# A change to a kernel

A Trainium2 kernel in raw Bass. Each change is traced through the code before it is run; then its result is given, and at the end why.

## The inputs

From the reference program:

~~~python
kernel_name = 'mk_conv_seq_d1_conv_nchw256_3f3193'
_drawn_inputs = setup_inputs
def setup_inputs(seed: int = 0):
    np.random.seed(seed)
    _w = jnp.asarray
    def _rec_inputs():
        import jax
        import jax.numpy as jnp
        _gk = jax.random.key(seed)
        x = -0.0002023 + 1 * jax.random.normal(jax.random.fold_in(_gk, 1), (32, 256, 28, 28), jnp.float32)
        return x
    x = _rec_inputs()
    def _L0_conv_setup():
        import jax, jax.numpy as jnp
        import numpy as np
        KH = KW = 9
        PAD = KH // 2
        NUM_LEVELS = 2
        ANG_LEVELS = 6
        FACBASE = 2
        NBINS = NUM_LEVELS * ANG_LEVELS
        BH, BW = (4, 3)
        EPS = 1e-05
        DN = ('NCHW', 'OIHW', 'NCHW')
        def _logpolar_masks():
            masks = np.zeros((NBINS, 1, KH, KW), np.float32)
            cy, cx = (KH // 2, KW // 2)
            two_pi = 2.0 * np.pi
            for i in range(KH):
                for j in range(KW):
                    dy, dx = (i - cy, j - cx)
                    r = np.hypot(dy, dx)
                    if r < 1.0:
                        continue
                    lev = int(np.floor(np.log(r) / np.log(FACBASE)))
                    lev = min(max(lev, 0), NUM_LEVELS - 1)
                    th = np.arctan2(dy, dx) % two_pi
                    ang = min(int(th / (two_pi / ANG_LEVELS)), ANG_LEVELS - 1)
                    masks[lev * ANG_LEVELS + ang, 0, i, j] = 1.0
            cnt = masks.sum(axis=(1, 2, 3), keepdims=True)
            return masks / np.maximum(cnt, 1.0)
        _MASKS = _logpolar_masks()
        def log_pooling(x):
            B, C, H, W = x.shape
            k = jnp.asarray(_MASKS, dtype=x.dtype)
            y = jax.lax.conv_general_dilated(x.reshape(B * C, 1, H, W), k, (1, 1), [(PAD, PAD), (PAD, PAD)], dimension_numbers=DN)
            y = y.reshape(B, C, BH, BW, H, W)
            y = y.transpose(0, 1, 4, 2, 5, 3)
            return y.reshape(B, C, BH * H, BW * W)
        key = jax.random.key(seed)
        ks = jax.random.split(key, 4)
        B, C, H, W = (32, 256, 28, 28)
        return {'x': jax.random.normal(ks[0], (B, C, H, W), jnp.float32), 'w_conv1': jax.random.normal(ks[1], (C, C, BH, BW), jnp.float32) * 0.02, 'w_center': jax.random.normal(ks[2], (C, C, 1, 1), jnp.float32) * 0.05, 'b_center': jax.random.normal(ks[3], (C,), jnp.float32) * 0.01, 'gamma': jnp.ones((C,), jnp.float32), 'beta': jnp.zeros((C,), jnp.float32)}
    _L0_conv_all = _L0_conv_setup()
    _L0_conv_in = {k: v for k, v in _L0_conv_all.items() if k in ('w_conv1', 'w_center', 'b_center', 'gamma', 'beta', )}
    del _L0_conv_all
    return {
        "x": x,
        "L0_conv_w_conv1": _L0_conv_in["w_conv1"],
        "L0_conv_w_center": _L0_conv_in["w_center"],
        "L0_conv_b_center": _L0_conv_in["b_center"],
        "L0_conv_gamma": _L0_conv_in["gamma"],
        "L0_conv_beta": _L0_conv_in["beta"],
    }
def setup_inputs(seed=0):
    import zlib
    import numpy as np
    out = dict(_drawn_inputs(seed))
    spreads = {'L0_conv_gamma': (1.0, 0.2), 'L0_conv_beta': (0.0, 0.1)}
    factors = {}
    for name, (base, spread) in spreads.items():
        noise = np.random.default_rng([zlib.crc32(name.encode()), seed]).standard_normal(out[name].shape)
        drawn = base * np.exp(spread * noise) if base else spread * noise
        out[name] = jnp.asarray(drawn.astype(out[name].dtype))
    for name, factor in factors.items():
        out[name] = (out[name] * factor).astype(out[name].dtype)
    return out
~~~

## The kernel

This version passes the check below. Parts that the changes do not touch are left out, as marked.

~~~python
from contextlib import ExitStack
import concourse.bass as bass
import numpy as np
from concourse import mybir
def conv_bn_relu_program(nc, x, x_wide, w_raw, w_side, b_center, gamma, beta, out, y_dram):
    F32 = mybir.dt.float32
    F32R = mybir.dt.float32r
    ALU = mybir.AluOpType
    ACT = mybir.ActivationFunctionType
    AXIS_X = mybir.AxisListType.X
    IMAGES, P, CH, W, H = x.shape
    EDGE, RIM = 2, 4
    TALL_PITCH = H + 2 * RIM
    CHANNELS = P * CH
    HW = H * W
    U = W // 2
    HALF = U * H
    EPS = 1e-5
    SHORTER = HALF - U
    TALL = H + 2
    RAW_A, RAW_C, RAW_D, RAW_F, RAW_MID, RAW_OUTER = 0, 1, 2, 3, 4, 7
    RAW = 13
    TAP_M1, TAP_M2, TAP_C, TAP_D, TAP_F, TAP_A, TAP_OUTER = 0, 3, 6, 7, 8, 9, 10
    TAPS = 16
    INNER_TAPS = TAP_OUTER
    GROUPS = [(TAP_M1, TAP_C, None, 0.25), (TAP_C, TAP_D, RAW_C, 1.0), (TAP_D, TAP_F, RAW_D, 0.5),
# ... lines 27 to 29 left out
    M_GROUP, INNER_GROUPS, FIRST_OUTER_GROUP = 1, 5, 6
    PAIRS = 3
    PAIR_PLACES = [[(1, 0), (0, 0)], [(1, 0), (0, 0)], [(0, 2), (0, 0)]]
    PAIR_SHAPE = [(U - 1, H), (U - 1, H), (U, H - 2)]
    HALF_PLANE = (U - 1) * H
    assert HALF_PLANE == U * (H - 2)
    PAIR = 4 * HALF_PLANE
    ROW3_H, ROW3V_H = H + 4, H + 5
    EDGES = 4
    ROW3_AT, ROW3V_AT = 3, 2
    ROW2_H = ENDS_H = TALL_PITCH
    X_PAD = (W + 2) * H
    BANK = 512
    MBANK = 2 * CH
    ctx = ExitStack()
    with ctx:
        def sb(name, size, dt=F32):
            return ctx.enter_context(nc.sbuf_tensor(name, [P, size], dt))
        def sem(name):
            return ctx.enter_context(nc.semaphore(name))
        def view(buf, first, *dims):
            whole = buf[:, :]
            return bass.AP(whole.tensor, whole.offset + first, [list(whole.ap[0]), *map(list, dims)])
        start_of, end_of, used = {}, {}, [0]
        with ExitStack() as phase1:
            def reused(name, size, dt=F32):
                size = -(-size // 8) * 8
                start_of[name] = used[0]
                used[0] += size
                end_of[name] = used[0]
                return phase1.enter_context(nc.sbuf_tensor(name, [P, size], dt))
            w_stage = reused("w_stage", CH * RAW * CHANNELS)
            spare = reused("spare", 10 * CH * HW - CH * RAW * CHANNELS)
            w_first = reused("w_first", 2 * INNER_TAPS * CHANNELS, F32R)
            w_first_outer = reused("w_first_outer", 2 * (TAPS - INNER_TAPS) * CHANNELS, F32R)
            d03 = reused("d03", ROW3_H * (W + 3) + EDGES)
            row2 = reused("row2", (W + 3) * ROW2_H)
            ends = reused("ends", W * ENDS_H)
            INNER = 6 * HALF
            inner_split = reused("inner_split", 2 * INNER, F32R)
            w_inner = reused("w_inner", 2 * INNER_TAPS * CHANNELS, F32R)
            pooled_split = reused("pooled_split", PAIRS * 2 * PAIR, F32R)
            w_outer = reused("w_outer", 2 * (TAPS - INNER_TAPS) * CHANNELS, F32R)
        PLACE = CH * HW
        PART = 16 * PLACE
# ... lines 75 to 77 left out
        def reused_view(first, *dims):
            if first < PART:
                return view(phase2, first, *dims)
            return view(phase2_rest, first - PART, *dims)
# ... lines 82 to 85 left out
        INNER_LOW = start_of["inner_split"] + INNER
        POOLED_LOW = start_of["pooled_split"] + PAIR
        def row3(first, *dims):
            return view(d03, ROW3_AT + first, *dims)
        def row3v(first, *dims):
            return reused_view(start_of["pooled_split"] + ROW3V_AT + first, *dims)
        def d_edges():
            return view(d03, 0, (TALL, 2 * U), (TALL - 1, 2))
        def row3v_edges():
            return row3v(-ROW3V_AT, (ROW3V_H, W + 3), (1, EDGES))
        def w_part(c, lo, tap):
            if tap < INNER_TAPS:
                return (w_first, w_inner)[c], (lo * INNER_TAPS + tap) * CHANNELS
            return (w_first_outer, w_outer)[c], (lo * (TAPS - INNER_TAPS) + tap - INNER_TAPS) * CHANNELS
        def w_sums(c, first, n):
            return view((y_stage, spare)[c], first * CHANNELS, (1, n * CHANNELS))
        SIDES = 3
        ALL_LO = len(GROUPS) + INNER_GROUPS
        def outer_weights(g):
            a, b = (t - INNER_TAPS for t in GROUPS[g][:2])
            n = (1, (b - a) * CHANNELS)
            return (view(w_outer, a * CHANNELS, n),
                    view(w_outer, (TAPS - INNER_TAPS + a) * CHANNELS, n),
                    view(spare, (6 + a) * CHANNELS, n))
        def first_middle(m, first, *dims):
            return view(spare, 12 * CHANNELS + m * CH * HW + first, *dims)
        LAST = IMAGES - 1
        PLACES = used[0] // PLACE
        SLOTS = 1 + PLACES // 2
        assert IMAGES % SLOTS == 0
        ROUNDS = IMAGES // SLOTS
        def places_within(name):
            return end_of[name] // PLACE
        AFTER_STAGE = places_within("spare")
        AFTER_FIRST_INNER = places_within("w_first")
        AFTER_FIRST = places_within("w_first_outer")
        AFTER_SUMS = places_within("ends")
        AFTER_INNER = places_within("w_inner")
        AFTER_PAIR = (start_of["pooled_split"] + 2 * 2 * PAIR) // PLACE
        ALL_PLACES = 2 * (SLOTS - 1)
        def tail_image(round_, d):
            turn = SLOTS * round_ + d
            return {0: LAST, 1: LAST - 1, LAST: 0}.get(turn, turn - 1)
        def y_place(image, first, *dims):
            if isinstance(image, int) and image == LAST - 1:
                return view(phase2, first, *dims)
            return view(y_stage, first, *dims)
        def y_slot(d):
            return y_stage[:, :] if d == 0 else reused_view(2 * (d - 1) * PLACE, (1, PLACE))
        def x_slot(d, o):
            if d == 0:
                return view(x_pad, o * X_PAD + 2 * H, (1, HW))
            return reused_view((2 * d - 1) * PLACE + o * HW, (1, HW))
        def x_slot_whole(d):
            if d == 0:
                return view(x_pad, 2 * H, (X_PAD, CH), (1, HW))
            return reused_view((2 * d - 1) * PLACE, (HW, CH), (1, HW))
# ... lines 143 to 154 left out
        bn_scale = sb("bn_scale", CH)
        bn_shift = sb("bn_shift", CH)
        acc = ctx.enter_context(nc.psum_tensor("acc", [P, 8 * BANK], F32))
        params_loaded = sem("params_loaded")
        w_loaded = [[sem(f"w_loaded{c}{part}") for part in range(2)] for c in range(CH)]
        w_sides_ready = sem("w_sides_ready")
        w_sums_ready = sem("w_sums_ready")
        w_moved = sem("w_moved")
        w_hi_ready = sem("w_hi_ready")
        w_lo_ready = sem("w_lo_ready")
        w_outer_hi_ready = sem("w_outer_hi_ready")
        w_outer_begun = sem("w_outer_begun")
        w_outer_lo_ready = [sem(f"w_outer_lo_ready{k}") for k in range(2)]
        zeroed = sem("zeroed")
        warmed_up = sem("warmed_up")
        x_loaded = [sem(f"x_loaded{c}") for c in range(CH)]
        d_ready = sem("d_ready")
        v_ready = sem("v_ready")
        inner_hi_ready = sem("inner_hi_ready")
        inner_lo_ready = sem("inner_lo_ready")
        row2_begun = sem("row2_begun")
        row2_ready = sem("row2_ready")
        ends_begun = sem("ends_begun")
        sum_turns = sem("sum_turns")
        row3_ready = sem("row3_ready")
# ... lines 180 to 207 left out
        WARM_UP = 70
        KINDS = 2
        MOMENTS = KINDS * CH
        FREE = 1
        def wait_from_one(engine, semaphore, count):
            if isinstance(count, int) and count <= 0:
                return
            engine.wait_ge(semaphore, count)
        block = ctx.enter_context(nc.Block())
        ZEROED = 9
        @block.gpsimd
        def _(pool):
# ... lines 220 to 227 left out
            def add_from(image, c, buf, first_column, n_columns):
                return pool.dma_start(view(buf, 0, (1, n_columns * TALL_PITCH)),
                                      x_wide[bass.ds(image, 1), :, c, bass.ds(
                                          (first_column + EDGE) * TALL_PITCH, n_columns * TALL_PITCH)]
                                      .rearrange("n p f -> p (n f)"), accum_op=ALU.add)
            def wait_first(semaphore, count):
                pool.wait_ge(semaphore, count)
                nc.gpsimd.sem_inc(sum_turns, 1)
            def image_sums(image):
                for c in range(CH):
                    s = CH * image + c
                    wait_first(row2_begun, s + 1)
                    add_from(image, c, row2, -1, W + 3).then_inc(row2_ready, 16)
                    wait_first(ends_begun, s + 1)
                    add_from(image, c, ends, 2, W).then_inc(ends_ready, 16)
                    if isinstance(image, int) and image == 0:
                        (sum_weights, low_outer_weights)[c]()
                    if isinstance(image, int) and image == 1 and c == 0:
                        add_first_middle()
            def sum_weights():
                pool.dma_start(w_sums(1, 3, 3), w_side[:, 0, :]).then_inc(w_sides_ready, 16)
                for k in range(1, SIDES):
                    wait_first(w_sides_ready, 16 * k)
                    pool.dma_start(w_sums(1, 3, 3), w_side[:, k, :], accum_op=ALU.add).then_inc(w_sides_ready, 16)
            def low_outer_weights():
                for g in range(INNER_GROUPS, len(GROUPS)):
                    high, low, whole = outer_weights(g)
                    wait_first(w_outer_begun, g - INNER_GROUPS + 1)
                    pool.dma_start(low.bitcast(F32), whole, accum_op=ALU.add).then_inc(w_outer_lo_ready[g - INNER_GROUPS], 16)
            def add_first_middle():
                wait_first(y_ready, CH + FREE)
                wait_first(first_spread, 1)
                for m in range(2):
                    if m > 0:
                        wait_first(first_added, 16 * m)
                    pool.dma_start(y_stage[:, :], first_middle(m, 0, (1, CH * HW)), accum_op=ALU.add)\
                        .then_inc(first_added, 16)
            image_sums(0)
            image_sums(1)
            with pool.Fori(2, IMAGES) as image:
                image_sums(image)
            for round_ in range(1, ROUNDS):
                for d in range(SLOTS):
                    pool.wait_ge(stored[d], 16 * round_)
                    pool.dma_start(x_slot_whole(d), x[tail_image(round_, d)].rearrange("p c w h -> p c (w h)"))\
                        .then_inc(tail_x_loaded[d], 16)
        @block.sync
        def _(sp):
            def load_x(image, c):
                sp.dma_start(view(x_pad, c * X_PAD + 2 * H, (1, HW)),
                             x[bass.ds(image, 1), :, c].rearrange("n p w h -> p (n w h)"))\
                    .then_inc(x_loaded[c], 16)
            def load_weights(c, part):
                first, end = ((0, RAW_OUTER), (RAW_OUTER, RAW))[part]
                sp.dma_start(view(w_stage, (c * RAW + first) * CHANNELS, (1, (end - first) * CHANNELS)),
                             w_raw[:, c, first:end, :].rearrange("p k o -> p (k o)"))\
                    .then_inc(w_loaded[c][part], 16)
            def image_steps(image, first=False, last=False):
                for c in range(CH):
                    if not last:
                        sp.wait_ge(row3_ready, CH * image + c + 1)
                        sp.wait_ge(v_ready, CH * image + c + 1)
                        sp.wait_ge(ends_begun, CH * image + c + 1)
                        load_x(image + 1, c)
                    if c == 0 and not first and not last:
                        sp.wait_ge(y_ready, CH * image + FREE)
                        sp.dma_start(y_dram[bass.ds(image - 1, 1)].rearrange("n p f -> p (n f)"),
                                     y_stage[:, :]).then_inc(y_saved, 16)
            def load_tail_y(round_, d):
                sp.dma_start(y_slot(d), y_dram[tail_image(round_, d)]).then_inc(tail_loaded[d], 16)
            def load_tail_x(round_, d):
                sp.dma_start(x_slot_whole(d), x[tail_image(round_, d)].rearrange("p c w h -> p c (w h)"))\
                    .then_inc(tail_loaded[d], 16)
            def load_places(first, end):
                for k in range(max(first, 1), min(end, ALL_PLACES)):
                    (load_tail_x if k % 2 else load_tail_y)(0, 1 + k // 2)
            load_x(0, 0)
            load_weights(0, 0)
            sp.wait_ge(row2_ready, 16)
            load_weights(0, 1)
            load_x(0, 1)
            load_weights(1, 0)
            load_weights(1, 1)
            for dst, src in ((bias, b_center), (gam, gamma), (bet, beta)):
                sp.dma_start(dst[:, :], src).then_inc(params_loaded, 16)
            image_steps(0, first=True)
            sp.wait_ge(first_added, 32)
            with sp.Fori(1, LAST - 2) as image:
                image_steps(image)
            image_steps(LAST - 2)
            sp.wait_ge(w_lo_ready, ALL_LO)
            for k in range(2):
                sp.wait_ge(w_outer_lo_ready[k], 16)
            sp.wait_ge(y_saved, 16 * (LAST - 3))
            load_places(1, 2)
            image_steps(LAST - 1)
            load_places(2, 9)
            image_steps(LAST, last=True)
            sp.wait_ge(y_saved, 16 * (LAST - 1))
            load_places(9, AFTER_STAGE)
            sp.wait_ge(inner_done, CH * IMAGES - 1)
            load_places(AFTER_STAGE, AFTER_FIRST_INNER)
            sp.wait_ge(pooled_done, PAIRS * (CH * IMAGES - 1))
            load_places(AFTER_FIRST_INNER, AFTER_FIRST)
# ... lines 332 to 347 left out
        def _(act):
            def split_weights(c, groups):
                for g in groups:
                    a, b, raw, factor = GROUPS[g]
                    if raw is None:
                        act.wait_ge(w_sums_ready, c + 1)
                        source = w_sums(c, 0, b - a)
                    else:
                        act.wait_ge(w_loaded[c][raw >= RAW_OUTER], 16)
                        source = view(w_stage, (c * RAW + raw) * CHANNELS, (1, (b - a) * CHANNELS))
                    dst, at = w_part(c, 0, a)
                    nc.scalar.activation(view(dst, at, (1, (b - a) * CHANNELS)), source, ACT.Copy,
                                         scale=factor).then_inc(w_hi_ready, 1)
            def begin_outer_weights(g):
                a, b, raw, factor = GROUPS[g]
                high, low, whole = outer_weights(g)
                source = view(w_stage, (RAW + raw) * CHANNELS, (1, (b - a) * CHANNELS))
                act.wait_ge(w_loaded[1][1], 16)
                nc.scalar.activation(high, source, ACT.Copy, scale=factor).then_inc(w_outer_hi_ready, 1)
                nc.scalar.activation(whole, source, ACT.Copy, scale=factor)
                act.wait_ge(w_outer_hi_ready, g - INNER_GROUPS + 1)
                nc.scalar.activation(low, high.bitcast(F32), ACT.Copy, scale=-1.0).then_inc(w_outer_begun, 1)
            def split_inner(s):
                act.wait_ge(v_ready, s + 1)
                nc.scalar.activation(view(inner_split, 0, (1, SD)), reused_view(INNER_LOW, (1, SD)), ACT.Copy)\
                    .then_inc(inner_hi_ready, 1)
                nc.scalar.activation(view(inner_split, SD, (HALF, 2), (H, U), (1, H)),
                                     view(d03, 2, (U * TALL - 2, 2), (TALL, U), (1, H)), ACT.Copy)\
                    .then_inc(inner_hi_ready, 1)
            def begin_sum(image, c, buf, n_columns, begun):
                act.wait_ge(x_loaded[c], 16 * (image + 1))
                nc.scalar.activation(view(buf, RIM, (TALL_PITCH, n_columns), (1, H)),
                                     view(x_pad, c * X_PAD, (H, n_columns), (1, H)), ACT.Copy).then_inc(begun, 1)
            def begin_row2(image, c):
                begin_sum(image, c, row2, W + 3, row2_begun)
            def begin_ends(image, c):
                begin_sum(image, c, ends, W, ends_begun)
            def split_pooled(s, j):
                act.wait_ge(pooled_ready, PAIRS * s + j + 1)
                nc.scalar.activation(view(pooled_split, 2 * j * PAIR, (1, PAIR)),
                                     reused_view(POOLED_LOW + 2 * j * PAIR, (1, PAIR)), ACT.Copy)\
                    .then_inc(pooled_hi_ready, 1)
            def copy_middle(image):
                act.wait_ge(m_done, image + 1)
                wait_from_one(act, y_measured, MOMENTS * image)
                if isinstance(image, int) and image == LAST:
                    act.wait_ge(y_saved, 16 * (LAST - 1))
                else:
                    wait_from_one(act, y_saved, 16 * image)
                for m in range(2):
                    nc.scalar.activation(y_place(image, m * H, (HW, CH), (2 * H, U), (1, H)),
                                         view(acc, (MBANK + CH * m) * BANK, (BANK, CH), (1, U), (U, H)), ACT.Copy)\
                        .then_inc(m_copied, 1)
            def copy_first_middle():
                act.wait_ge(m_done, 1)
                for m in range(2):
                    nc.scalar.activation(first_middle(m, 0, (HW, CH), (2 * H, U), (1, H)),
                                         view(acc, (MBANK + CH * m) * BANK, (BANK, CH), (1, U), (U, H)), ACT.Copy)\
                        .then_inc(m_copied, 1)
            def take_first():
                for m in range(2):
                    act.wait_ge(m_copied, m + 1 + FREE)
                    spread = nc.scalar.activation(first_middle(m, H, (HW, CH), (2 * H, U), (1, H)),
                                                  first_middle(m, 0, (HW, CH), (2 * H, U), (1, H)), ACT.Copy,
                                                  scale=(1.0, -1.0)[m])
                spread.then_inc(first_spread, 1)
                act.wait_ge(w_lo_ready, ALL_LO)
                act.wait_ge(pooled_done, PAIRS * CH)
                for o in range(CH):
                    nc.scalar.activation(view(y_stage, o * HW, (H, 2), (2 * H, U), (1, H)),
                                         view(acc, 2 * o * BANK, (BANK, 2), (H, U), (1, H)), ACT.Copy)\
                        .then_inc(y_ready, 1)
            def make_pivot():
                act.wait_ge(first_added, 32)
                for o in range(CH):
                    wait_from_one(act, pivot_ready, o)
                    nc.scalar.activation(unread[:, :], view(y_stage, o * HW, (1, HW)), ACT.Identity,
                                         scale=-1.0 / HW, accum_out=minus_pivot[:, o:o + 1])\
                        .then_inc(pivot_ready, 1)
            def measure(image, o):
                act.wait_ge(y_ready, CH * image + o + 1 + FREE)
                act.wait_ge(pivot_ready, CH)
                for kind, function in enumerate((ACT.Identity, ACT.Square)):
                    wait_from_one(act, y_measured, MOMENTS * image + KINDS * o + kind)
                    nc.scalar.activation(unread[:, :], y_place(image, o * HW, (1, HW)), function,
                                         bias=minus_pivot[:, o:o + 1],
                                         accum_out=sums[:, bass.ds((kind * CH + o) * IMAGES + image, 1)])\
                        .then_inc(y_measured, 1)
            def image_steps(image, first=False, second=False, last=False):
                for c in range(CH):
                    s = CH * image + c
                    if c == 0 and second:
                        copy_first_middle()
                    elif c == 0 and not first:
                        copy_middle(image - 1)
                    if first and c == 1:
                        begin_outer_weights(INNER_GROUPS)
                    split_inner(s)
                    if c == 0 and second:
                        take_first()
                    if c == 1 and second:
                        make_pivot()
                        measure(image - 1, 0)
                    if c == 1 and not first:
                        measure(image - 1, 1)
                    if first:
                        split_weights(c, range(len(GROUPS) if c == 0 else INNER_GROUPS))
                        act.wait_ge(warmed_up, 1)
                    if first and c == 1:
                        begin_outer_weights(INNER_GROUPS + 1)
                    following = (image, 1) if c == 0 else (image + 1, 0)
                    ended = last and c == CH - 1
                    split_pooled(s, 0)
                    act.wait_ge(pooled_ready, PAIRS * s + 2)
                    if not ended:
                        begin_row2(*following)
                    split_pooled(s, 1)
                    split_pooled(s, 2)
                    if not ended:
                        begin_ends(*following)
                    if c == 0 and not first and not second:
                        measure(image - 1, 0)
            act.sem_inc(m_copied, FREE)
# ... lines 471 to 486 left out
            for round_ in range(ROUNDS):
                for d in range(SLOTS):
                    turn = round_ * SLOTS + d
                    for o in range(CH):
                        act.wait_ge(scaled, CH * turn + o + 1)
                        nc.scalar.activation(x_slot(d, o), x_slot(d, o), ACT.Relu,
                                             bias=bn_shift[:, o:o + 1]).then_inc(relu_done, 1)
                    act.wait_ge(relu_done, CH * (turn + 1))
                    act.dma_start(out[tail_image(round_, d)].rearrange("p c w h -> p c (w h)"),
                                  x_slot_whole(d)).then_inc(stored[d], 16)
        @block.vector
        def _(dve):
            add = lambda out_, a, b: nc.vector.tensor_tensor(out_, a, b, ALU.add)
            sub = lambda out_, a, b: nc.vector.tensor_tensor(out_, a, b, ALU.subtract)
            chain = [0]
            def link(ins):
                chain[0] += 1
                ins.then_inc(bn_chain, 1)
                dve.wait_ge(bn_chain, chain[0])
            def transform_weights(c):
                def raw(k, n=1):
                    return view(w_stage, (c * RAW + k) * CHANNELS, (1, n * CHANNELS))
                def side(k):
                    return w_sums(0, 3 + k, 1)
                dve.wait_ge(w_loaded[c][0], 16)
                if c == 0:
                    nc.vector.scalar_tensor_tensor(out=side(0), in0=raw(RAW_F), scalar=2.0, in1=raw(RAW_D),
                                                   op0=ALU.mult, op1=ALU.add)
                    add(side(1), raw(RAW_A), raw(RAW_D))
                    nc.vector.scalar_tensor_tensor(out=side(2), in0=raw(RAW_C), scalar=2.0, in1=raw(RAW_A),
                                                   op0=ALU.mult, op1=ALU.add).then_inc(w_moved, 1)
                    dve.wait_ge(w_moved, 1)
                else:
                    dve.wait_ge(w_sides_ready, SIDES * 16)
                nc.vector.scalar_tensor_tensor(out=w_sums(c, 0, 3), in0=raw(RAW_MID, 3), scalar=2.0,
                                               in1=w_sums(c, 3, 3), op0=ALU.mult, op1=ALU.add)\
                    .then_inc(w_moved, 1)
                dve.wait_ge(w_moved, c + 2)
                nc.vector.scalar_tensor_tensor(out=w_sums(c, 3, 3), in0=raw(RAW_MID, 3), scalar=-2.0,
                                               in1=w_sums(c, 3, 3), op0=ALU.mult, op1=ALU.add)\
                    .then_inc(w_sums_ready, 1)
            def lo_of_weights(c, groups):
                for g in groups:
                    a, b, raw, factor = GROUPS[g]
                    dve.wait_ge(w_hi_ready, c * len(GROUPS) + g + 1)
                    if raw is None:
                        source = w_sums(c, 0, b - a)
                    else:
                        source = view(w_stage, (c * RAW + raw) * CHANNELS, (1, (b - a) * CHANNELS))
                    hi, hi_at = w_part(c, 0, a)
                    lo, lo_at = w_part(c, 1, a)
                    nc.vector.scalar_tensor_tensor(
                        out=view(lo, lo_at, (1, (b - a) * CHANNELS)), in0=source, scalar=factor,
                        in1=view(hi, hi_at, (1, (b - a) * CHANNELS)).bitcast(F32),
                        op0=ALU.mult, op1=ALU.subtract).then_inc(w_lo_ready, 1)
            every_other_column = (2 * H, U), (1, H)
            def take_middle(image):
                dve.wait_ge(m_copied, 2 * image + 2 + FREE)
                even, odd = (y_place(image, q * H, (HW, CH), *every_other_column) for q in range(2))
                add(even, even, odd).then_inc(middle_summed, 1)
                dve.wait_ge(middle_summed, image + 1)
                nc.vector.scalar_tensor_tensor(out=odd, in0=odd, scalar=-2.0, in1=even,
                                               op0=ALU.mult, op1=ALU.add).then_inc(middle_taken, 1)
            def take_y(image):
                dve.wait_ge(pooled_done, PAIRS * CH * (image + 1))
                dve.wait_ge(middle_taken, image + 1 + FREE)
                for o in range(CH):
                    y = y_place(image, o * HW, (H, 2), (2 * H, U), (1, H))
                    add(y, view(acc, 2 * o * BANK, (BANK, 2), (H, U), (1, H)), y).then_inc(y_ready, 1)
            def pooled_place(s, j, first, *dims):
                wait_from_one(dve, pooled_done, PAIRS * s - PAIRS + j + 1)
                return reused_view(POOLED_LOW + 2 * j * PAIR + first, *dims)
            def pooled_sums(s, j, box, box_at, box_between, box_h, other, other_at, other_between, other_h):
                u, h = PAIR_SHAPE[j]
                add(pooled_place(s, j, 0, (PAIR // 2, 2), (h, 2 * u), (1, h)),
                    box(box_at, (box_between, 2), (box_h, 2 * u), (1, h)),
                    view(other, other_at, (other_between, 2), (other_h, 2 * u), (1, h))).then_inc(pooled_ready, 1)
            def short_sum(s, m):
                u, h = PAIR_SHAPE[2]
                return add(pooled_place(s, 2, m * PAIR // 2, (HALF_PLANE, 2), (h, u), (1, h)),
                           row3(ROW3_H + 1 + 4 * m, (ROW3_H, 2), (2 * ROW3_H, u), (1, h)),
                           view(ends, RIM - 2 + 6 * m, (ENDS_H, 2), (2 * ENDS_H, u), (1, h)))
            def lo_of_pooled(s, j):
                dve.wait_ge(pooled_hi_ready, PAIRS * s + j + 1)
                sub(view(pooled_split, (2 * j + 1) * PAIR, (1, PAIR)),
                    reused_view(POOLED_LOW + 2 * j * PAIR, (1, PAIR)),
                    view(pooled_split, 2 * j * PAIR, (1, PAIR)).bitcast(F32))\
                    .then_inc(pooled_lo_ready, 1)
            def columns(c, first_column, step, n, *more):
                return view(x_pad, c * X_PAD + (first_column + 2) * H, *more, (step * H, n), (1, H))
# ... lines 577 to 592 left out
            def lo_of_sums(s):
                dve.wait_ge(inner_hi_ready, 2 * s + 1)
                sub(view(inner_split, INNER, (1, SD)), reused_view(INNER_LOW, (1, SD)),
                    view(inner_split, 0, (1, SD)).bitcast(F32)).then_inc(inner_lo_ready, 1)
            def lo_of_shifted(s):
                dve.wait_ge(inner_hi_ready, 2 * s + 2)
                sub(view(inner_split, INNER + SD, (HALF, 2), (H, U), (1, H)),
                    view(d03, 2, (U * TALL - 2, 2), (TALL, U), (1, H)),
                    view(inner_split, SD, (HALF, 2), (H, U), (1, H)).bitcast(F32)).then_inc(inner_lo_ready, 1)
            def three_columns(image, c):
# ... lines 603 to 605 left out
                wait_from_one(dve, pooled_done, PAIRS * s - PAIRS + 1)
                if not (isinstance(image, int) and s == 0):
                    nc.vector.memset(row3v_edges(), 0.0)
                dve.wait_ge(inner_lo_ready, 2 * s + 2)
                nc.vector.memset(row3(-ROW3_AT, (ROW3_H, W + 3), (1, EDGES)), 0.0)
                add(row3(1, (ROW3_H, W + 2), (1, H)), view(row2, 4, (ROW2_H, W + 2), (1, H)),
                    columns(c, 0, 1, W + 2)).then_inc(row3_ready, 1)
                dve.wait_ge(row3_ready, s + 1)
                add(row3v(2, (ROW3V_H, W + 2), (1, H + 1)), row3(0, (ROW3_H, W + 2), (1, H + 1)),
                    row3(1, (ROW3_H, W + 2), (1, H + 1))).then_inc(row3v_ready, 1)
            def boxes(s):
                dve.wait_ge(row3v_ready, s + 1)
                three = row3(1, (ROW3_H, W + 2), (1, H + 2))
                add(three, row3v(1, (ROW3V_H, W + 2), (1, H + 2)), three).then_inc(box3_ready, 1)
                dve.wait_ge(box3_ready, s + 1)
                four = row3v(0, (ROW3V_H, W + 2), (1, H + 3))
                add(four, four, row3v(2, (ROW3V_H, W + 2), (1, H + 3))).then_inc(box4_ready, 1)
            def first_sum(s):
                dve.wait_ge(box4_ready, s + 1)
                pooled_sums(s, 0, row3v, 0, 4 * ROW3V_H + 3, ROW3V_H, row2, 0, 5 * ROW2_H + 8, ROW2_H)
            def second_sum(s):
                dve.wait_ge(box3_ready, s + 1)
                pooled_sums(s, 1, row3, 4, 4 * ROW3_H - 4, ROW3_H, row2, 8, 5 * ROW2_H - 8, ROW2_H)
            def third_sum(s):
                dve.wait_ge(ends_ready, 16 * (s + 1))
                short_sum(s, 0)
                short_sum(s, 1).then_inc(pooled_ready, 1)
            def first_image():
                for c in range(CH):
                    differences(0, c)
                    transform_weights(c)
                    lo_of_sums(c)
                    lo_of_weights(c, range(INNER_GROUPS))
                    lo_of_shifted(c)
                    three_columns(0, c)
                    boxes(c)
                    first_sum(c)
                    second_sum(c)
                    if c == 0:
                        lo_of_weights(c, [FIRST_OUTER_GROUP - 1])
                    lo_of_pooled(c, 0)
                    third_sum(c)
                    if c == 0:
                        lo_of_weights(c, range(FIRST_OUTER_GROUP, len(GROUPS)))
                    lo_of_pooled(c, 1)
                    lo_of_pooled(c, 2)
            def image_steps(image, second=False):
                for c in range(CH):
                    s = CH * image + c
                    differences(image, c)
                    if c == 1:
                        lo_of_pooled(s - 1, PAIRS - 1)
                    elif not second:
                        take_middle(image - 1)
                    lo_of_sums(s)
                    lo_of_shifted(s)
                    three_columns(image, c)
                    boxes(s)
                    if not second and c == 0:
                        take_y(image - 1)
                    first_sum(s)
                    second_sum(s)
                    lo_of_pooled(s, 0)
                    third_sum(s)
                    lo_of_pooled(s, 1)
                    if c == CH - 1:
                        lo_of_pooled(s, PAIRS - 1)
# ... lines 673 to 687 left out
            link(sub(var[:, :], totals[:, CH:2 * CH], square[:, :]))
            nc.vector.tensor_scalar(var[:, :], var[:, :], 0.0, EPS, ALU.max, ALU.add).then_inc(var_ready, 1)
            dve.wait_ge(params_loaded, 48)
            dve.wait_ge(pivot_ready, CH)
            link(sub(mean[:, :], totals[:, 0:CH], minus_pivot[:, :]))
            link(add(mean[:, :], mean[:, :], bias[:, :]))
            link(sub(bn_shift[:, :], bias[:, :], mean[:, :]))
            dve.wait_ge(std_ready, 1)
            link(nc.vector.reciprocal(rstd[:, :], std[:, :]))
            link(nc.vector.tensor_tensor(newton[:, :], rstd[:, :], rstd[:, :], ALU.mult))
            link(nc.vector.tensor_tensor(newton[:, :], newton[:, :], var[:, :], ALU.mult))
            link(nc.vector.tensor_scalar(newton[:, :], newton[:, :], -0.5, 1.5, ALU.mult, ALU.add))
            link(nc.vector.tensor_tensor(rstd[:, :], rstd[:, :], newton[:, :], ALU.mult))
            link(nc.vector.tensor_tensor(bn_scale[:, :], rstd[:, :], gam[:, :], ALU.mult))
            link(nc.vector.tensor_tensor(bn_shift[:, :], bn_shift[:, :], bn_scale[:, :], ALU.mult))
            add(bn_shift[:, :], bn_shift[:, :], bet[:, :]).then_inc(bn_ready, 1)
            for round_ in range(ROUNDS):
                for d in range(SLOTS):
                    wait_from_one(dve, tail_loaded[d], 16 * round_ + 32 * (d > 0) - 16 * (d == 1))
                    wait_from_one(dve, tail_x_loaded[d], 16 * round_)
                    for o in range(CH):
                        nc.vector.scalar_tensor_tensor(
                            out=x_slot(d, o), in0=y_slot(d)[:, o * HW:(o + 1) * HW],
                            scalar=bn_scale[:, o:o + 1], in1=x_slot(d, o), op0=ALU.mult, op1=ALU.add)\
                            .then_inc(scaled, 1)
        @block.tensor
        def _(pe):
            def products(c, o, tap, place, buf, hi, lo, *dims, start=False, stop=False):
                hi_w, hi_at = w_part(c, 0, tap)
                lo_w, lo_at = w_part(c, 1, tap)
                hi_w, lo_w = (view(w, at + o * P, (1, P)) for w, at in ((hi_w, hi_at), (lo_w, lo_at)))
                hi_in, lo_in = view(buf, hi, *dims), view(buf, lo, *dims)
                nc.tensor.matmul(place, hi_w, hi_in, start=start, stop=False)
                nc.tensor.matmul(place, lo_w, hi_in, start=False, stop=False)
                return nc.tensor.matmul(place, hi_w, lo_in, start=False, stop=stop)
            pe.wait_ge(zeroed, 2)
            zeros = pooled_split[:, 2 * PAIR:2 * PAIR + HALF]
            for k in range(WARM_UP):
                warm = nc.tensor.matmul(view(acc, 7 * BANK, (1, HALF)), zeros[:, 0:P], zeros,
                                        start=True, stop=True)
            warm.then_inc(warmed_up, 1)
            with pe.Fori(0, IMAGES) as image:
                for c in range(CH):
                    s = CH * image + c
                    pe.wait_ge(w_lo_ready, c * len(GROUPS) + M_GROUP)
                    pe.wait_ge(inner_lo_ready, 2 * s + 1)
                    if c == 0:
                        pe.wait_ge(m_copied, 2 * image + FREE)
                    for m, (tap, data) in enumerate(((TAP_M1, D1), (TAP_M2, D2))):
                        for o in range(CH):
                            bank = (MBANK + CH * m + o) * BANK
                            products(c, o, tap + 1, view(acc, bank, (1, HALF)),
                                     inner_split, data, INNER + data, (1, HALF), start=c == 0)
                            products(c, o, tap, view(acc, bank + U, (1, SHORTER)),
                                     inner_split, data, INNER + data, (1, SHORTER))
                            last = products(c, o, tap + 2, view(acc, bank, (1, SHORTER)),
                                            inner_split, data + U, INNER + data + U, (1, SHORTER), stop=c == CH - 1)
                    if c == CH - 1:
                        last.then_inc(m_done, 1)
                    pe.wait_ge(w_lo_ready, c * len(GROUPS) + INNER_GROUPS)
                    pe.wait_ge(inner_lo_ready, 2 * s + 2)
                    for o in range(CH):
                        if c == 0:
                            pe.wait_ge(y_ready, CH * image + FREE)
                        for q, (with_v, with_d) in enumerate(((TAP_D, TAP_C), (TAP_A, TAP_F))):
                            place = view(acc, (2 * o + q) * BANK, (1, HALF))
                            at = VD + q * HALF
                            products(c, o, with_v, place, inner_split, at, INNER + at, (1, HALF), start=c == 0)
                            at = SD + q * HALF
                            last = products(c, o, with_d, place, inner_split, at, INNER + at, (1, HALF))
                    last.then_inc(inner_done, 1)
                    for j in range(PAIRS):
                        if c == 0:
                            pe.wait_ge(w_lo_ready, min(FIRST_OUTER_GROUP + j, len(GROUPS)))
                        elif j < 2:
                            pe.wait_ge(w_outer_lo_ready[j], 16)
                        pe.wait_ge(pooled_lo_ready, PAIRS * s + j + 1)
                        u, h = PAIR_SHAPE[j]
                        for m, (u0, h0) in enumerate(PAIR_PLACES[j]):
                            for o in range(CH):
                                for q in range(2):
                                    place = view(acc, (2 * o + q) * BANK + u0 * H + h0, (H, u), (1, h))
                                    between, step = (HALF_PLANE, h) if j == 2 else (h, 2 * h)
                                    at = 2 * j * PAIR + m * PAIR // 2 + q * between
                                    last = products(c, o, TAP_OUTER + 2 * j + m, place, pooled_split, at, at + PAIR,
                                                    (step, u), (1, h), stop=c == CH - 1 and j == PAIRS - 1 and m == 1)
                        last.then_inc(pooled_done, 1)
def kernel(x, L0_conv_w_conv1, L0_conv_w_center, L0_conv_b_center, L0_conv_gamma, L0_conv_beta):
# ... lines 776 to 785 left out
    by_half = np.arange(channels).reshape(128, halves).T.reshape(-1)
    w_raw = np.ascontiguousarray(w[:, order][:, :, by_half].reshape(128, halves, len(order), channels))
    a, c, d, f = (w_raw[:, 1, k] for k in range(4))
    w_side = np.stack([np.concatenate(part, axis=1) for part in ((d, d, a), (f, a, c), (f, np.zeros_like(a), c))], axis=1)
    def per_partition(v):
        return np.ascontiguousarray(np.asarray(v).reshape(128, -1))
# ... lines 792 to 805 left out
    args = [nc.dram_tensor(name, a.shape, f32, kind="ExternalInput").ap() for name, a in arrays.items()]
    out = nc.dram_tensor("out", (images, 128, halves, width, height), f32, kind="ExternalOutput").ap()
    y_dram = nc.dram_tensor("y_dram", (images, 128, halves * height * width), f32, kind="Internal").ap()
# ... lines 809 to 813 left out
~~~

## The check

Each version is built for the chip and then run in the instruction-level simulator with its race detector on. The run must end, and the outputs must be finite and agree with the reference within bounds. A version can fail by a data race, a semaphore race, a deadlock, NaN or inf, wrong values, a read of memory that it has not written, or a refusal by the build. The simulator fills memory that was never written with NaN and refuses most reads of bytes that still belong to an earlier tile.

## Change 1, to the kernel above

~~~diff
--- before.py
+++ after.py
@@ -100,13 +100,15 @@
         def w_sums(c, first, n):
             return view((y_stage, spare)[c], first * CHANNELS, (1, n * CHANNELS))
         SIDES = 3
-        ALL_LO = len(GROUPS) + INNER_GROUPS
-        def outer_weights(g):
+        OUTER_TURN = {(0, 6): 1, (1, 5): 2, (1, 6): 3}
+        ALL_LO = len(GROUPS) - 1 + INNER_GROUPS
+        def outer_weights(c, g):
             a, b = (t - INNER_TAPS for t in GROUPS[g][:2])
             n = (1, (b - a) * CHANNELS)
-            return (view(w_outer, a * CHANNELS, n),
-                    view(w_outer, (TAPS - INNER_TAPS + a) * CHANNELS, n),
-                    view(spare, (6 + a) * CHANNELS, n))
+            split = (w_first_outer, w_outer)[c]
+            return (view(split, a * CHANNELS, n),
+                    view(split, (TAPS - INNER_TAPS + a) * CHANNELS, n),
+                    view(spare, ((25, 6)[c] + a) * CHANNELS, n))
         def first_middle(m, first, *dims):
             return view(spare, 12 * CHANNELS + m * CH * HW + first, *dims)
         LAST = IMAGES - 1
@@ -164,7 +166,7 @@
         w_lo_ready = sem("w_lo_ready")
         w_outer_hi_ready = sem("w_outer_hi_ready")
         w_outer_begun = sem("w_outer_begun")
-        w_outer_lo_ready = [sem(f"w_outer_lo_ready{k}") for k in range(2)]
+        w_outer_lo_ready = [sem(f"w_outer_lo_ready{k}") for k in range(3)]
         zeroed = sem("zeroed")
         warmed_up = sem("warmed_up")
         x_loaded = [sem(f"x_loaded{c}") for c in range(CH)]
@@ -247,13 +249,18 @@
             def sum_weights():
                 pool.dma_start(w_sums(1, 3, 3), w_side[:, 0, :]).then_inc(w_sides_ready, 16)
                 for k in range(1, SIDES):
+                    if k == SIDES - 1:
+                        low_outer(0, INNER_GROUPS + 1)
                     wait_first(w_sides_ready, 16 * k)
                     pool.dma_start(w_sums(1, 3, 3), w_side[:, k, :], accum_op=ALU.add).then_inc(w_sides_ready, 16)
+            def low_outer(c, g):
+                high, low, whole = outer_weights(c, g)
+                wait_first(w_outer_begun, OUTER_TURN[c, g])
+                pool.dma_start(low.bitcast(F32), whole, accum_op=ALU.add)\
+                    .then_inc(w_outer_lo_ready[OUTER_TURN[c, g] - 1], 16)
             def low_outer_weights():
                 for g in range(INNER_GROUPS, len(GROUPS)):
-                    high, low, whole = outer_weights(g)
-                    wait_first(w_outer_begun, g - INNER_GROUPS + 1)
-                    pool.dma_start(low.bitcast(F32), whole, accum_op=ALU.add).then_inc(w_outer_lo_ready[g - INNER_GROUPS], 16)
+                    low_outer(1, g)
             def add_first_middle():
                 wait_first(y_ready, CH + FREE)
                 wait_first(first_spread, 1)
@@ -316,7 +323,7 @@
                 image_steps(image)
             image_steps(LAST - 2)
             sp.wait_ge(w_lo_ready, ALL_LO)
-            for k in range(2):
+            for k in range(3):
                 sp.wait_ge(w_outer_lo_ready[k], 16)
             sp.wait_ge(y_saved, 16 * (LAST - 3))
             load_places(1, 2)
@@ -358,14 +365,15 @@
                     dst, at = w_part(c, 0, a)
                     nc.scalar.activation(view(dst, at, (1, (b - a) * CHANNELS)), source, ACT.Copy,
                                          scale=factor).then_inc(w_hi_ready, 1)
-            def begin_outer_weights(g):
+            def begin_outer_weights(c, g):
                 a, b, raw, factor = GROUPS[g]
-                high, low, whole = outer_weights(g)
-                source = view(w_stage, (RAW + raw) * CHANNELS, (1, (b - a) * CHANNELS))
-                act.wait_ge(w_loaded[1][1], 16)
+                high, low, whole = outer_weights(c, g)
+                source = view(w_stage, (c * RAW + raw) * CHANNELS, (1, (b - a) * CHANNELS))
+                act.wait_ge(w_loaded[c][1], 16)
+                turn = OUTER_TURN[c, g]
                 nc.scalar.activation(high, source, ACT.Copy, scale=factor).then_inc(w_outer_hi_ready, 1)
                 nc.scalar.activation(whole, source, ACT.Copy, scale=factor)
-                act.wait_ge(w_outer_hi_ready, g - INNER_GROUPS + 1)
+                act.wait_ge(w_outer_hi_ready, turn)
                 nc.scalar.activation(low, high.bitcast(F32), ACT.Copy, scale=-1.0).then_inc(w_outer_begun, 1)
             def split_inner(s):
                 act.wait_ge(v_ready, s + 1)
@@ -441,7 +449,7 @@
                     elif c == 0 and not first:
                         copy_middle(image - 1)
                     if first and c == 1:
-                        begin_outer_weights(INNER_GROUPS)
+                        begin_outer_weights(1, INNER_GROUPS)
                     split_inner(s)
                     if c == 0 and second:
                         take_first()
@@ -451,10 +459,9 @@
                     if c == 1 and not first:
                         measure(image - 1, 1)
                     if first:
-                        split_weights(c, range(len(GROUPS) if c == 0 else INNER_GROUPS))
+                        split_weights(c, range(len(GROUPS) - 1 if c == 0 else INNER_GROUPS))
                         act.wait_ge(warmed_up, 1)
-                    if first and c == 1:
-                        begin_outer_weights(INNER_GROUPS + 1)
+                        begin_outer_weights(c, INNER_GROUPS + 1)
                     following = (image, 1) if c == 0 else (image + 1, 0)
                     ended = last and c == CH - 1
                     split_pooled(s, 0)
@@ -528,7 +535,7 @@
             def lo_of_weights(c, groups):
                 for g in groups:
                     a, b, raw, factor = GROUPS[g]
-                    dve.wait_ge(w_hi_ready, c * len(GROUPS) + g + 1)
+                    dve.wait_ge(w_hi_ready, c * (len(GROUPS) - 1) + g + 1)
                     if raw is None:
                         source = w_sums(c, 0, b - a)
                     else:
@@ -645,8 +652,6 @@
                         lo_of_weights(c, [FIRST_OUTER_GROUP - 1])
                     lo_of_pooled(c, 0)
                     third_sum(c)
-                    if c == 0:
-                        lo_of_weights(c, range(FIRST_OUTER_GROUP, len(GROUPS)))
                     lo_of_pooled(c, 1)
                     lo_of_pooled(c, 2)
             def image_steps(image, second=False):
@@ -729,7 +734,7 @@
             with pe.Fori(0, IMAGES) as image:
                 for c in range(CH):
                     s = CH * image + c
-                    pe.wait_ge(w_lo_ready, c * len(GROUPS) + M_GROUP)
+                    pe.wait_ge(w_lo_ready, c * (len(GROUPS) - 1) + M_GROUP)
                     pe.wait_ge(inner_lo_ready, 2 * s + 1)
                     if c == 0:
                         pe.wait_ge(m_copied, 2 * image + FREE)
@@ -744,7 +749,7 @@
                                             inner_split, data + U, INNER + data + U, (1, SHORTER), stop=c == CH - 1)
                     if c == CH - 1:
                         last.then_inc(m_done, 1)
-                    pe.wait_ge(w_lo_ready, c * len(GROUPS) + INNER_GROUPS)
+                    pe.wait_ge(w_lo_ready, c * (len(GROUPS) - 1) + INNER_GROUPS)
                     pe.wait_ge(inner_lo_ready, 2 * s + 2)
                     for o in range(CH):
                         if c == 0:
@@ -757,10 +762,10 @@
                             last = products(c, o, with_d, place, inner_split, at, INNER + at, (1, HALF))
                     last.then_inc(inner_done, 1)
                     for j in range(PAIRS):
-                        if c == 0:
-                            pe.wait_ge(w_lo_ready, min(FIRST_OUTER_GROUP + j, len(GROUPS)))
+                        if c == j == 0:
+                            pe.wait_ge(w_lo_ready, FIRST_OUTER_GROUP)
                         elif j < 2:
-                            pe.wait_ge(w_outer_lo_ready[j], 16)
+                            pe.wait_ge(w_outer_lo_ready[c + j - 1], 16)
                         pe.wait_ge(pooled_lo_ready, PAIRS * s + j + 1)
                         u, h = PAIR_SHAPE[j]
                         for m, (u0, h0) in enumerate(PAIR_PLACES[j]):
~~~

### Trace

1. Hunks in order.
 - `OUTER_TURN` is new and `ALL_LO` changes; `outer_weights` takes `c` and picks `w_first_outer` or `w_outer`, with `whole` in `spare` at base 25 or 6.
 - `w_outer_lo_ready` grows from 2 to 3 semaphores.
 - Pool: new `low_outer(c, g)`, called for (0, 6) inside `sum_weights`, and for (1, 5), (1, 6) later.
 - SP: waits on three semaphores before tail loads.
 - ACT: `begin_outer_weights(c, g)`, using `OUTER_TURN` counts on `w_outer_hi_ready` and raising `w_outer_begun`.
 - ACT: its calls; half 0 splits one group fewer, and (c, 6) begins for both halves.
 - DVE: `w_hi_ready` base changes; the half-0 low part of group 6 is dropped.
 - PE: `w_lo_ready` bases change; outer-pair waits become `w_outer_lo_ready[c + j - 1]`.

2. Sizes. The old list had two semaphores for groups 5 and up, so `len(GROUPS)` is 7. The old PE waits 6, 7, 7 for j = 0, 1, 2 put taps 10–11 in group 5 and taps 12–15 in group 6. With `CHANNELS` = 256 and `HW` = 784, `spare` has 15680 − 6656 = 9024 elements.

3. Does the new `whole` for (0, 6) collide inside `spare`? Here a = 2, so it occupies (25+2)·256 = 6912 to 7936. `w_sums(1, ...)` ends at 1536, the half-1 `whole` at 3072, and `first_middle` at 3072 + 2·1568 = 6208. The range is disjoint and inside 9024. In reused space it is 13568–14592, in places 8 and 9; SP waits for all three `w_outer_lo_ready` before `load_places(1, 2)`, so tail loads come after its read.

4. Are low parts placed where the matmul looks? For half 0, `low` begins at (6+2)·256 = 2048 of `w_first_outer`; `w_part(0, 1, 12)` gives (1·6 + 2)·256 = 2048. They agree. For half 1 group 5, both give 6·256 = 1536 of `w_outer`. ACT writes `low` as −high and the DMA adds `whole`, giving whole − high. Accumulation is issued from GpSimd, which the Trainium skill requires for an accumulating DMA.

5. Do counts of `w_hi_ready` and `w_lo_ready` agree? ACT raises hi six times for half 0 (groups 0–5), then five for half 1. DVE waits 1..6, then 6 + g + 1 = 7..11. DVE raises lo 5 + 1, then 5: total 11, and `ALL_LO` = 7 − 1 + 5 = 11. PE half 1 waits 6 + 1 = 7 and 6 + 5 = 11. Consistent.

6. Do the turn counts follow ACT's order? In image 0, c = 0 runs `begin_outer_weights(0, 6)` (turn 1); c = 1 runs (1, 5) (turn 2) before `split_inner`, then (1, 6) (turn 3). The added line sits inside `if first:`, so no later image repeats it. Pool waits `w_outer_begun` at 1, 2, 3 in that order. Consistent.

7. Can Pool's early wait deadlock? Pool waits for begun ≥ 1 between the second and third `w_side` transfers; DVE's `transform_weights(1)` needs `w_sides_ready` 48. ACT reaches (0, 6) after `split_inner(0)`, `w_sums_ready` 1, `w_loaded[0][1]` and `warmed_up`. Those come from DVE's `differences(0, 0)` and `transform_weights(0)`, from SP after `row2_ready` 16, and from PE's warm-up. None needs DVE's half 1. The initial `begin_row2`/`begin_ends` calls are in lines left out. No cycle appears in the printed lines.

8. Does the extra `wait_first` disturb `sum_turns`? It adds one increment; no printed wait reads that semaphore. Lines left out could, and nothing is concluded from them.

9. Which semaphore does each low-part DMA raise? `.then_inc(w_outer_lo_ready[OUTER_TURN[c, g] - 1], 16)`: (0, 6) raises [0], (1, 5) raises [1], (1, 6) raises [2].

10. Which does PE await? The line is `pe.wait_ge(w_outer_lo_ready[c + j - 1], 16)`.
 - c = 0, j = 0: `w_lo_ready` ≥ 6, covering taps 10–11 of half 0. Correct.
 - c = 0, j = 1: index 0, the (0, 6) DMA, covering taps 12–15 for j = 1 and 2. Correct.
 - c = 1, j = 0: index 1 + 0 − 1 = 0. That is again (0, 6), already met; the matmuls read taps 10–11 of `w_outer`, whose low part the (1, 5) DMA writes, raising [1].
 - c = 1, j = 1: index 1, the (1, 5) DMA; the matmuls read taps 12–13 of `w_outer`, written by (1, 6), which raises [2].
 - c = 1, j = 2: no wait; taps 14–15 are also from (1, 6).
 PE never awaits [2]. Each half-1 wait is one DMA too early.

11. Does another chain order those DMAs before PE in image 0? For c = 1, j = 0 PE also waits `pooled_lo_ready` ≥ 4. That comes from DVE `lo_of_pooled(1, 0)`, after ACT `split_pooled(1, 0)`, which follows `begin_outer_weights(1, 6)` on ACT. So ACT's −high writes are covered, but the DMA completions are not: no ACT or DVE instruction printed for image 0 waits on `w_outer_lo_ready`.
 For j = 1, `pooled_lo_ready` ≥ 5 follows `third_sum(1)`, which waits `ends_ready` 32. The half-1 ends DMA is issued by Pool before (1, 5) and (1, 6), so its completion says nothing about them. The Trainium skill states that DMAs on one queue are not ordered by placement and only the completion semaphore proves landing. The next Pool transfer, row2 of image 1, is likewise no predecessor of these matmuls.

12. What does the failure look like? In image 0, `nc.tensor.matmul(place, lo_w, hi_in, ...)` for c = 1, taps 10 and 12–15, reads `w_outer` low bytes that an unordered accumulating DMA may still write. Read early, they hold −high, which would also spoil the sums. SP's later wait on all three does not order PE in image 0.

13. The riskier candidates, the early Pool wait and the `spare` space, close. The uncovered pair of accesses exists on every schedule, since no wait connects them; wrong values would need unlucky timing and rank second. The forecast is that the race detector reports a data race on the low half of `w_outer` between the Pool DMA and the half-1 outer matmuls of image 0.

Verdict before the run: it fails with a data race (chance of passing: 3 in 100).

### Result

The version failed with a data race.

~~~text
RaceCondition: Single-core race (core 0)
READ(w_outer) without proper synchronization with prior op WRITE(w_outer) that updates w_outer_lo_ready1 to 16, but this READ only waited on w_outer_lo_ready1 >= 0. The prior op is SDMA packets on SWDGE queue 0 (qPoolDynamic) engines 0,1,2,3,4,5,6,7,8,9,10,11,12,13,14,15 (#8 on engine 0).
Prior Instruction I-85 :  PL DMACopy out=[dt.float32@w_outer_set+1536:[[3072, 128], [1, 512]]] in=[dt.float32@spare_set+1536:[[9024, 128], [1, 512]]] queue=qPoolDynamic mode=Copy oob_is_err=True cce_op=AluOpType.add single_packet=False ant_dge_precooked=False  update:S[w_outer_lo_ready1]+=16
Current Instruction I-1785 :  PE Matmult out=[dt.float32@acc_set+28:[[4096, 128], [1, 364]]] in=[dt.float32r@pooled_split_set:[[8736, 128], [56, 13], [1, 28]], dt.float32r@w_outer_set+1536:[[3072, 128], [1, 128]]] start_tensor_calc=False stop_tensor_calc=False tile_size=(128, 128) tile_position=(0, 0) 
~~~

## Trying a fix

Steps 10 and 11 found this. PL I-85 is the (1, 5) DMA, adding 512 elements at `w_outer`+1536 and raising `w_outer_lo_ready1`; PE I-1785 reads there, having waited for >= 0 on it. Index `2 * c + j - 1` supplies [0], [1], [2].

~~~diff
--- before.py
+++ after.py
@@ -766,5 +766,5 @@
                             pe.wait_ge(w_lo_ready, FIRST_OUTER_GROUP)
                         elif j < 2:
-                            pe.wait_ge(w_outer_lo_ready[c + j - 1], 16)
+                            pe.wait_ge(w_outer_lo_ready[2 * c + j - 1], 16)
                         pe.wait_ge(pooled_lo_ready, PAIRS * s + j + 1)
                         u, h = PAIR_SHAPE[j]
~~~

Half 0 at j = 1 still waits on [0]; half 1 now waits on [1] for taps 10 and 11, and on [2] before taps 12 to 15. Each semaphore has one DMA and reaches 16, so later images pass at once. The new waits could expose a cycle, but Pool issues both DMAs without needing half-1 products. A hidden fault around the new use of `spare` or in left-out lines is the remaining, smaller risk. Chance of passing: 91 in 100.

The patched version passed the check.

The run confirms that the index `2 * c + j - 1` cures the fault under the check; the patched version was not run on a chip. No order beyond the need is added: each awaited DMA writes low weights that the next matmuls read. Change 1 stays whole, and of the low-weight DMAs the products of half 0 at j = 1 still wait only for (0, 6). The doubts about a cycle and about `spare` did not come true.

## Why change 1 failed

The deciding rule is that a read must be ordered after the completion of the DMA that writes its bytes, for example by a wait on that DMA's semaphore or by a chain of waits that begins with one; the Trainium skill's DMA page says that only the full completion increment shows that the data has landed. Before the change half 1 waited on `w_outer_lo_ready[j]`, and the DMAs of groups 5 and 6 raised exactly those indices. A chip has no other such order either, so matmuls could read weights not yet completed (not run).

The trace in hindsight. The forecast was right. Step 10 decided it by evaluating `c + j - 1` for each half and pair; step 11 ruled out `pooled_lo_ready` and `ends_ready` as a substitute order. The message names only the pair c = 1, j = 0; the fault at c = 1, j = 1 follows from the same expression, and the patched version lacks it.

The list in step 12 leaves out tap 11, which step 10 includes and which the (1, 5) DMA also writes. The patched version keeps the early pool-queue wait, the `spare` range 6912 to 7936 and the new counts, so the doubts of steps 3, 5, 7 and 8 are settled for the check. Steps 7 and 8 met left-out lines and said so.

To carry over. When a change adds a producer in front of an indexed list of semaphores, tabulate the index each producer raises beside the index each consumer awaits, for every loop value, and check that every index raised is awaited by the reader of those bytes, or by another instruction that the reader is ordered after.
